# Moving the second layernorm's small operations and the list-row field copies from GpSimd to VectorE for the last groups of the first phase

A Trainium2 kernel in raw Bass, reviewed for correctness before it was run.

## The reference

~~~python
import numpy as np
import jax
import jax.numpy as jnp
def _softmax(x, axis=-1):
    return jax.nn.softmax(x, axis=axis)
def _gelu(x):
    return jax.nn.gelu(x, approximate=True)
def _silu(x):
    return jax.nn.silu(x)
def _sigmoid(x):
    return jax.nn.sigmoid(x)
def _layernorm(x, axis=-1, eps=1e-05):
    m = jnp.mean(x, axis=axis, keepdims=True)
    v = jnp.var(x, axis=axis, keepdims=True)
    return (x - m) / jnp.sqrt(v + eps)
def _scatter_add(tgt, idx, src, axis=0):
    return tgt.at[idx].add(src)
def _segment_sum(src, seg, n):
    return jax.ops.segment_sum(src, seg, n)
kernel_name = 'mk_adj_ffn_d1_adj_r2_1a37ab'
def setup_inputs(seed: int=0):
    np.random.seed(seed)
    _w = jnp.asarray
    def _rec_inputs():
        import jax
        import jax.numpy as jnp
        _gk = jax.random.key(seed)
        x = -0.0002422 + 1 * jax.random.normal(jax.random.fold_in(_gk, 1), (128, 128, 128), jnp.float32)
        _a = jax.random.bernoulli(jax.random.fold_in(_gk, 2), 0.125, (128, 128, 128))
        _a = jnp.logical_or(_a, jnp.swapaxes(_a, -1, -2))
        _a = jnp.logical_or(_a, jnp.eye(128, dtype=bool))
        adj = _a.astype(jnp.int32)
        return (x, adj)
    x, adj = _rec_inputs()
    def _L0_gnn_setup():
        import jax, jax.numpy as jnp
        import numpy as np
        NEG_INF = -9000000000000000.0
        LEAKY_SLOPE = 0.2
        key = jax.random.key(seed)
        k1, k2, k3, k4, k5, k6 = jax.random.split(key, 6)
        B, N, D = (256, 200, 128)
        hidden = jax.random.normal(k1, (B, N, D), dtype=jnp.float32)
        adj = jax.random.randint(k2, (B, N, N), 0, 5, dtype=jnp.int32)
        a0 = jax.random.normal(k3, (D,), dtype=jnp.float32)
        a1 = jax.random.normal(k4, (D,), dtype=jnp.float32)
        a2 = jax.random.normal(k5, (D,), dtype=jnp.float32)
        a3 = jax.random.normal(k6, (D,), dtype=jnp.float32)
        return {'hidden': hidden, 'adj': adj, 'a0': a0, 'a1': a1, 'a2': a2, 'a3': a3}
    _L0_gnn_all = _L0_gnn_setup()
    _L0_gnn_in = {k: v for k, v in _L0_gnn_all.items() if k in ('a0', 'a1', 'a2', 'a3')}
    del _L0_gnn_all
    def _L0_ffn_setup():
        import jax, jax.numpy as jnp
        import numpy as np
        D_MODEL = 128
        N_EXPERTS = 16
        HIDDEN = 256
        SCALE = 0.02
        key = jax.random.key(seed)
        ks = jax.random.split(key, 5)
        x = jax.random.normal(ks[0], (4, 4096, D_MODEL), dtype=jnp.float32)
        gate_w = jax.random.normal(ks[1], (D_MODEL, N_EXPERTS), dtype=jnp.float32) * SCALE
        gate_b = jnp.zeros((N_EXPERTS,), dtype=jnp.float32)
        w1 = jax.random.normal(ks[2], (N_EXPERTS, D_MODEL, HIDDEN), dtype=jnp.float32) * SCALE
        w2 = jax.random.normal(ks[3], (N_EXPERTS, D_MODEL, HIDDEN), dtype=jnp.float32) * SCALE
        w3 = jax.random.normal(ks[4], (N_EXPERTS, HIDDEN, D_MODEL), dtype=jnp.float32) * SCALE
        return {'x': x, 'gate_w': gate_w, 'gate_b': gate_b, 'w1': w1, 'w2': w2, 'w3': w3}
    _L0_ffn_all = _L0_ffn_setup()
    _L0_ffn_in = {k: v for k, v in _L0_ffn_all.items() if k in ('gate_w', 'gate_b', 'w1', 'w2', 'w3')}
    del _L0_ffn_all
    return {'x': x, 'adj': adj, 'L0_gnn_a0': _L0_gnn_in['a0'], 'L0_gnn_a1': _L0_gnn_in['a1'], 'L0_gnn_a2': _L0_gnn_in['a2'], 'L0_gnn_a3': _L0_gnn_in['a3'], 'L0_ffn_gate_w': _L0_ffn_in['gate_w'], 'L0_ffn_gate_b': _L0_ffn_in['gate_b'], 'L0_ffn_w1': _L0_ffn_in['w1'], 'L0_ffn_w2': _L0_ffn_in['w2'], 'L0_ffn_w3': _L0_ffn_in['w3']}
def reference(x, adj, L0_gnn_a0, L0_gnn_a1, L0_gnn_a2, L0_gnn_a3, L0_ffn_gate_w, L0_ffn_gate_b, L0_ffn_w1, L0_ffn_w2, L0_ffn_w3):
    import jax
    import jax.numpy as jnp
    def _L0_gnn_ref(hidden, adj, a0, a1, a2, a3):
        import jax, jax.numpy as jnp
        import numpy as np
        NEG_INF = -9000000000000000.0
        LEAKY_SLOPE = 0.2
        def edge_score(a):
            s = jnp.einsum('bid,bjd->bij', hidden * a, hidden)
            return jax.nn.leaky_relu(s, LEAKY_SLOPE)
        e0, e1, e2, e3 = (edge_score(a0), edge_score(a1), edge_score(a2), edge_score(a3))
        alpha = jnp.where(adj == 1, e0, NEG_INF)
        alpha = jnp.where(adj == 2, e1, alpha)
        alpha = jnp.where(adj == 3, e2, alpha)
        alpha = jnp.where(adj == 4, e3, alpha)
        alpha = jax.nn.softmax(alpha, axis=-1)
        return jnp.matmul(alpha, hidden)
    def _L0_ffn_ref(x, gate_w, gate_b, w1, w2, w3):
        import jax, jax.numpy as jnp
        import numpy as np
        D_MODEL = 128
        N_EXPERTS = 16
        HIDDEN = 256
        SCALE = 0.02
        n_experts = w1.shape[0]
        logits = jnp.einsum('bsd,de->bse', x, gate_w) + gate_b
        probs = jax.nn.softmax(logits, axis=-1)
        top_probs, top_idx = jax.lax.top_k(probs, 2)
        top_probs = top_probs / jnp.sum(top_probs, axis=-1, keepdims=True)
        dispatch = jnp.sum(jax.nn.one_hot(top_idx, n_experts, dtype=x.dtype) * top_probs[..., None], axis=-2)
        h1 = jnp.einsum('bsd,edh->bseh', x, w1)
        h2 = jnp.einsum('bsd,edh->bseh', x, w2)
        hidden = jax.nn.silu(h1) * h2
        expert_out = jnp.einsum('bseh,eho->bseo', hidden, w3)
        return jnp.einsum('bseo,bse->bso', expert_out, dispatch)
    x = x + _L0_gnn_ref(_layernorm(x, axis=-1), adj, L0_gnn_a0, L0_gnn_a1, L0_gnn_a2, L0_gnn_a3)
    x = x + _L0_ffn_ref(_layernorm(x, axis=-1), L0_ffn_gate_w, L0_ffn_gate_b, L0_ffn_w1, L0_ffn_w2, L0_ffn_w3)
    return x
_drawn_inputs = setup_inputs
def setup_inputs(seed=0):
    import zlib
    import numpy as np
    out = dict(_drawn_inputs(seed))
    spreads = {'L0_ffn_gate_b': (0.0, 0.8)}
    factors = {'L0_ffn_gate_w': 8.0, 'L0_ffn_w1': 8.0, 'L0_ffn_w2': 8.0, 'L0_ffn_w3': 8.0}
    for name, (base, spread) in spreads.items():
        noise = np.random.default_rng([zlib.crc32(name.encode()), seed]).standard_normal(out[name].shape)
        drawn = base * np.exp(spread * noise) if base else spread * noise
        out[name] = jnp.asarray(drawn.astype(out[name].dtype))
    for name, factor in factors.items():
        out[name] = (out[name] * factor).astype(out[name].dtype)
    return out
~~~

## The kernel before

This version passed the check below.

Parts that the change does not touch are left out, as marked.

~~~python
import concourse.bass as bass
from concourse import mybir
from contextlib import ExitStack
def gnn_then_moe(nc: bass.Bass, x, adj, a0, a1, a2, a3, gate_w, gate_b, w1, w2, w3, out):
    f32, bf16, i32, u32, u16 = (mybir.dt.float32, mybir.dt.bfloat16, mybir.dt.int32, mybir.dt.uint32,
                                mybir.dt.uint16)
    ALU, ACT, AX = mybir.AluOpType, mybir.ActivationFunctionType, mybir.AxisListType.X
    ds = bass.ds
    P = 128
    B, N, D = x.shape
    E, _, H = w1.shape
    K = 4
    T = 4
    G = B // T
    C = T * D
    TOP = 2
    EPS = 1e-5
    SLOPE = 0.2
    ROOT = 2.0 ** 28
    SQUARES = 2
    TOKENS = B * N
    HC = H // P
    ROW = D + 6
    ROW2 = ROW + D
    RSTD, SHIFT, G0, SLOT1, G1, DEST = range(D, ROW)
    GATE = [G0, G1]
    W2 = 2 * P
    EW = 2 * H + HC * D
    UNIT = 1024
    AREA = 18 * UNIT
    IDLE = AREA - 3 * W2
    ROWS = E // 2 * AREA
    UP = 2 * H
    S = 12
    SURE = (TOKENS - E * (W2 - 1)) // W2
    PAIRS = TOKENS // W2 - SURE
    TILES = SURE + E // 2 + PAIRS
    TURNS_EACH = TILES // S
    BITS = 18
    MARK = 1 << BITS
    NOWHERE = 1 << 26
    EARLY = G - 6
    EARLY_TURNS = (EARLY * T * P - E * (W2 - 1)) // W2 // S
    LAST = 5
# ... lines 45 to 51 left out
    TILE = wholes[:first] + spread(mixed[:-LAST], spread(lones, wholes[first:])) + mixed[-LAST:]
    COPIES = [sum({"whole": 1, "lone": 0, "mixed": 2}[TILE[i][0]] for i in range(j % S, j + 1, S))
              for j in range(TILES)]
    HB, SB, XQ = 4, 6, 6
    T2 = 2 * T
    first_list = nc.dram_tensor("first_list", (ROWS, ROW), f32, kind="Internal").ap()
    second_list = nc.dram_tensor("second_list", (ROWS, ROW2), f32, kind="Internal").ap()
    x_v = x.rearrange("b n d -> n b d")
    adj_v = adj.rearrange("b n m -> n b m")
    table_row = nc.dram_tensor("table_row", (P, TOP), i32, kind="Internal").ap()
    out_rows = out.rearrange("b n d -> (b n) d")
    ctx = ExitStack()
    with ctx:
        def sb(name, shape, dt=f32):
            return ctx.enter_context(nc.sbuf_tensor(name, shape, dt))
        def pb(name, shape, dt=f32):
            return ctx.enter_context(nc.psum_tensor(name, shape, dt))
        def sem(name):
            return ctx.enter_context(nc.semaphore(name))
        X = sb("X", [P, XQ, C])
# ... lines 72 to 124 left out
        count = sb("count", [P, TOP, E])
        count_i = sb("count_i", [P, TOP, E], i32)
        full_i = sb("full_i", [P, TOP, E], i32)
        half_i = sb("half_i", [P, TOP, E], i32)
        units_i = sb("units_i", [P, TOP, E], i32)
        seq = sb("seq", [P, TOP, 3 * E])
        skip = sb("skip", [P, TOP, 3 * E])
# ... lines 132 to 136 left out
        tileno = sb("tileno", [P, 1])
        parity_i = sb("parity_i", [P, 1], i32)
        swap = sb("swap", [P, 1])
        past = sb("past", [P, TOP, 3 * E])
# ... lines 141 to 149 left out
        word = sb("word", [P, TOP])
        table = sb("table", [P, TOP], i32)
        table_i = sb("table_i", [1, P, TOP], i32)
        steps_f = sb("steps_f", [P, TOP, E])
        lone_i = sb("lone_i", [P, TOP, E], i32)
        early = sb("early", [P, TOP, E])
        ecount_i = sb("ecount_i", [P, E], i32)
        efull_i = sb("efull_i", [P, E], i32)
        eupto = sb("eupto", [P, E])
        epast = sb("epast", [P, E])
# ... lines 160 to 166 left out
        etable = sb("etable", [P, 1])
        etable_i = sb("etable_i", [1, P], i32)
        fstart = sb("fstart", [P, TOP, E])
        left = sb("left", [1, S])
        left_f = sb("left_f", [1, S])
        real_i = sb("real_i", [1, S], i32)
        padrow = sb("padrow", [P, TOP, E], i32)
        padf = sb("padf", [P, TOP, E])
        pads = sb("pads", [P, TOP, E])
        padding = sb("padding", [P, 2, ROW2])
        TURNS = 4
# ... lines 178 to 198 left out
        s_st1 = sem("s_st1")
        s_ve = sem("s_ve")
        s_rs = sem("s_rs")
        s_sh = sem("s_sh")
        s_neg = sem("s_neg")
        s_h = sem("s_h")
        s_hTp = sem("s_hTp")
# ... lines 206 to 219 left out
        s_x1 = sem("s_x1")
        s_st2 = sem("s_st2")
        s_x1Tp = sem("s_x1Tp")
        s_x1T = sem("s_x1T")
# ... lines 224 to 229 left out
        s_bestix = sem("s_bestix")
        s_dest = sem("s_dest")
        s_oh = sem("s_oh")
        s_cum = sem("s_cum")
# ... lines 234 to 241 left out
        s_slot = sem("s_slot")
        s_scat = [sem(f"s_scat{i}") for i in range(SB)]
        s_pad = sem("s_pad")
        s_count = sem("s_count")
# ... lines 246 to 271 left out
        CONSTS = 12
        AT = 2 * T * E
        def stage_v(p):
            return stage[:, p, :].rearrange("p (t c) -> p t c", t=T)
        def stage_pair(j):
            return stage[:, ds(2 * j % SB, 2), :].rearrange("p a (t c) -> p (a t) c", t=T)
        def wait(eng, s, value):
            if not isinstance(value, int) or value > 0:
# ... lines 280 to 285 left out
        LAST_LAG = 6
# ... lines 287 to 293 left out
        def pair(s, lag):
            return (s - lag) // 2 if 0 < s - lag < G and (s - lag) % 2 else None
        def norms(s):
            return slice(0 if s + 1 < G else 1, 2 if 0 <= s - 4 < G else 1)
        def tiles(eng, body, ahead, r, turns=1, between=None):
            first, end = r * TILES, (r + 1) * TILES
            def fixed(j):
# ... lines 301 to 317 left out
        def _(sp):
            def load_x(g):
                wait(sp, s_x1, g - XQ + 1)
                sp.dma_start(X[:, g % XQ, :].rearrange("p (t d) -> p t d", t=T),
                             x_v[:, ds(g * T, T), :]).then_inc(s_x[g % XQ], 16)
            def load_adj(g):
                wait(sp, s_squares, g - 1)
                sp.dma_start(adjt[:, g % 2, :].rearrange("p (t d) -> p t d", t=T),
                             adj_v[:, ds(g * T, T), :]).then_inc(s_adj[g % 2], 16)
            def load_expert(e):
                sp.dma_start(wts[:, ds(e * EW, H)], w1[ds(e, 1), :, :].rearrange("e d h -> d (e h)")
                             ).then_inc(s_w, 16)
                sp.dma_start(wts[:, ds(e * EW + H, H)], w2[ds(e, 1), :, :].rearrange("e d h -> d (e h)")
                             ).then_inc(s_w, 16)
                sp.dma_start(wts[:, ds(e * EW + 2 * H, HC * D)].rearrange("p (c o) -> p c o", c=HC),
                             w3[ds(e, 1), :, :].rearrange("e (c p) o -> p (e c) o", p=P)).then_inc(s_w, 16)
            load_x(0)
            load_adj(0)
# ... lines 336 to 352 left out
            def early_word(r, j):
                return sp.value_load(etable_i[0:1, ds(2 * j, 1)])
            def unit_word(r, i):
                return sp.value_load(table_i[0:1, ds(i, 1), r])
            def whole_word(r, j):
                return unit_word(r, 2 * j)
# ... lines 359 to 363 left out
            def copy_weights(word, u, a):
                e = (word >> BITS) & (E - 1)
                sp.dma_start(we[:, u, a, :], wts[:, ds(e * EW, UP)]).then_inc(s_we[u], 16)
            LISTS = ((first_list, ROW), (second_list, ROW2))
            def load_rows(r, word, u, a):
                rows, width = LISTS[r]
                sp.dma_start(xin[:, u, a, 0:width], rows[ds(rows_of(word), P), :]).then_inc(s_in[u], 16)
            def load_whole(r, word, u):
                rows, width = LISTS[r]
                sp.dma_start(xin[:, u, :, 0:width],
                             rows[ds(rows_of(word), W2), :].rearrange("(k p) c -> p k c", p=P)
                             ).then_inc(s_in[u], 16)
                sp.sem_inc(s_in[u], 16)
# ... lines 377 to 390 left out
            def load_whole_turns(r, word_of):
                with sp.Fori(r * TURNS_EACH + 1, r * TURNS_EACH + EARLY_TURNS) as n:
                    for u in range(S):
                        sp.wait_ge(s_z[u], n * 32)
                        sp.sem_inc(s_turn, 1)
                        load_whole(r, word_of(r, (n - r * TURNS_EACH) * S + u), u)
            for i in range(SB):
                sp.wait_ge(s_scat[i], len(range(i, EARLY, SB)) * T * 16)
            sp.wait_ge(s_w, 3 * E * 16)
            sp.wait_ge(s_etable, 1)
            for u in range(S):
                load_whole(0, early_word(0, u), u)
            load_whole_turns(0, early_word)
            for i in range(SB):
                sp.wait_ge(s_scat[i], len(range(i, G, SB)) * T * 16)
            sp.wait_ge(s_table, 16)
            sp.wait_ge(s_lone, 1)
# ... lines 408 to 426 left out
            for u in range(S):
                sp.wait_ge(s_z[u], 2 * TURNS_EACH * 32)
        @block.gpsimd
        def _(pool):
            nc.gpsimd.memset(ident[:, :], 0.0).then_inc(s_const2, 1)
            nc.gpsimd.memset(ones[:, :], 1.0).then_inc(s_const2, 1)
            nc.gpsimd.memset(minus_half[:, :, :], -0.5).then_inc(s_const, 1)
            nc.gpsimd.memset(before[:, :], 0.0).then_inc(s_const, 1)
            for k in range(SQUARES):
                nc.gpsimd.memset(shift[:, k:k + 1], -ROOT * (k + 1)).then_inc(s_const, 1)
            nc.gpsimd.memset(zeroE[:, :], 0.0).then_inc(s_const, 1)
            nc.gpsimd.memset(padding[:, :, :], 0.0).then_inc(s_const2, 1)
            nc.gpsimd.iota(eiota[:, :], [[1, E]], base=0, channel_multiplier=0,
                           allow_small_or_imprecise_dtypes=True).then_inc(s_const, 1)
            nc.gpsimd.iota(tileno[:, :], [[0, 1]], base=0, channel_multiplier=1,
                           allow_small_or_imprecise_dtypes=True).then_inc(s_const, 1)
            nc.gpsimd.iota(entry[:, :], [[1, 3 * E]], base=0, channel_multiplier=0,
                           allow_small_or_imprecise_dtypes=True).then_inc(s_const2, 1)
            nc.gpsimd.iota(nine[:, :], [[9, E]], base=0, channel_multiplier=0,
                           allow_small_or_imprecise_dtypes=True).then_inc(s_const2, 1)
            nc.gpsimd.iota(odd[:, :], [[0, E // 2], [1, 2]], base=0, channel_multiplier=0,
                           allow_small_or_imprecise_dtypes=True).then_inc(s_const2, 1)
            nc.gpsimd.iota(dest[:, :], [[N, B]], base=0, channel_multiplier=1).then_inc(s_const, 1)
            nc.gpsimd.iota(parity_i[:, :], [[0, 1]], base=0, channel_multiplier=1).then_inc(s_par, 1)
            nc.gpsimd.memset(unit[:, :], 0.0).then_inc(s_const2, 1)
            pool.wait_ge(s_const2, 7)
            nc.gpsimd.memset(unit[0:1, :], float(UNIT)).then_inc(s_const, 1)
            nc.gpsimd.affine_select(out=ident[:, :], in_=ident[:, :], compare_op=ALU.not_equal, fill=1.0,
                                    base=0, pattern=[[-1, P]], channel_multiplier=1).then_inc(s_const, 1)
            nc.gpsimd.affine_select(out=lower[:, :], in_=ones[:, :], compare_op=ALU.is_gt, fill=0.0,
                                    base=0, pattern=[[1, P]], channel_multiplier=-1).then_inc(s_const, 1)
            nc.gpsimd.memset(padding[:, :, SLOT1:SLOT1 + 1].bitcast(i32), NOWHERE).then_inc(s_pad, 1)
            nc.gpsimd.memset(padding[:, :, DEST:DEST + 1].bitcast(i32), NOWHERE).then_inc(s_pad, 1)
            nc.gpsimd.memset(takensum[:, :], 0.0).then_inc(s_const, 1)
            def send(g):
                pool.wait_ge(s_dest, 2 * g + 2)
                pool.wait_ge(s_slot, g // 2 + 1)
                pool.wait_ge(s_g2, g // 2 + 1)
                for t in range(T):
                    pool.indirect_dma_start(
                        first_list[:, :], bass.IndirectOffsetOnAxis(ap=slot[:, g % SB, t:t + 1], axis=0),
                        stage_v(g % SB)[:, t, :], None).then_inc(s_scat[g % SB], 16)
            def step(s, on):
                if on(5):
                    g = s - 5
                    wait(pool, s_scat[g % SB], g // SB * (T * 16))
                    pool.wait_ge(s_sh, s + 1)
                    nc.gpsimd.tensor_copy(stage_v(g % SB)[:, :, DEST].bitcast(i32), dest[:, ds(g * T, T)]
                                          ).then_inc(s_dest, 1)
                    nc.gpsimd.tensor_copy(stage_v(g % SB)[:, :, RSTD:SHIFT + 1], norm[:, (s + 1) % 2, 1, :, :]
                                          ).then_inc(s_dest, 1)
                if s < G + 4:
                    ln, b = norms(s), s % 2
                    wait(pool, s_st1, min(s + 2, G))
                    wait(pool, s_st2, s - 3)
                    nc.gpsimd.tensor_scalar(veps[:, b, ln, :], stats[:, b, ln, :, 2], 1.0 / D, EPS, ALU.mult, ALU.add
                                            ).then_inc(s_ve, 1)
                    wait(pool, s_sh, s + 1)
                    nc.gpsimd.tensor_scalar(negmean[:, ln, :], stats[:, b, ln, :, 1], -1.0, None, ALU.mult
                                            ).then_inc(s_neg, 1)
                    pool.wait_ge(s_ve, s + 2)
                    wait(pool, s_h, min(s, G))
                    wait(pool, s_scaled, s - 5)
                    wait(pool, s_dest, 2 * (s - 6) + 2)
                    nc.gpsimd.tensor_tensor(norm[:, b, ln, :, 0], veps[:, b, ln, :], minus_half[:, ln, :],
                                            ALU.pow).then_inc(s_rs, 1)
                    pool.wait_ge(s_rs, s + 2)
                    pool.wait_ge(s_neg, s + 2)
                    nc.gpsimd.tensor_tensor(norm[:, b, ln, :, 1], negmean[:, ln, :], norm[:, b, ln, :, 0], ALU.mult
                                            ).then_inc(s_sh, 1)
                if s == G + 3:
                    send(G - 5)
                if pair(s, 6) is not None:
                    j = pair(s, 6)
                    grp = stage_pair(j)
                    pool.wait_ge(s_g1, j + 1)
                    nc.gpsimd.tensor_tensor(grp[:, :, G1], e2[:, j % 2, :], grp[:, :, G0], ALU.mult
                                            ).then_inc(s_g2, 1)
                for g in to_send(s):
                    send(g)
            steps(step)
            def first_out(n, u, on):
                if on(-1):
                    done(pool, s_y, n, u, -1)
                    pool.sem_inc(s_turn2, 1)
                    u = (u - 1) % S
                    for k in range(2):
                        pool.indirect_dma_start(
                            second_list[:, :],
                            bass.IndirectOffsetOnAxis(ap=xin[:, u, k, SLOT1:SLOT1 + 1].bitcast(i32), axis=0),
                            xin[:, u, k, :], None, bounds_check=ROWS - 1, oob_is_err=False
                        ).then_inc(s_z[u], 16)
            def second_out(n, u, on):
                if on(-1):
                    done(pool, s_y, n, u, -1)
                    pool.sem_inc(s_turn2, 1)
                    u = (u - 1) % S
                    for k in range(2):
                        pool.indirect_dma_start(
                            out_rows[:, :],
                            bass.IndirectOffsetOnAxis(ap=xin[:, u, k, DEST:DEST + 1].bitcast(i32), axis=0),
                            xin[:, u, k, 0:D], None, bounds_check=TOKENS - 1, oob_is_err=False
                        ).then_inc(s_z[u], 16)
            tiles(pool, first_out, 0, 0)
            tiles(pool, second_out, 0, 1)
            for u in range(S):
                pool.wait_ge(s_z[u], len(range(u, TOP * TILES, S)) * 32)
        @block.scalar
        def _(act):
            act.wait_ge(s_const, CONSTS)
            nc.scalar.activation(unused[:, :], minus_half[:, 0, :], ACT.Exp)
            def step(s, on):
                b = s % 2
                if pair(s, 6) is not None:
                    j = pair(s, 6)
                    act.wait_ge(s_gap, j + 1)
# ... lines 543 to 585 left out
                if on(-1):
                    g = s + 1
                    act.wait_ge(s_sh, s + 2)
                    wait(act, s_O, g - HB + 1)
                    for t in range(T):
                        last = nc.scalar.activation(h[:, g % HB, t * D:(t + 1) * D], X[:, g % XQ, t * D:(t + 1) * D],
                                                    ACT.Identity, scale=norm[:, b, 0, t, 0:1],
                                                    bias=norm[:, b, 0, t, 1:2])
                    last.then_inc(s_h, 1)
            steps(step)
# ... lines 596 to 606 left out
            def pad(r, rows, width, e):
                row = act.value_load(padrow[0:1, r, e:e + 1], min_val=0, max_val=ROWS - P)
                act.dma_start(rows[ds(row, P), :], padding[:, 0, 0:width]).then_inc(s_padded[r], 16)
            def table_and_pads(j):
                if j == 4:
# ... lines 612 to 627 left out
        def _(dve):
            v = nc.vector
            def constants():
# ... lines 631 to 636 left out
                for r in range(TOP):
                    v.tensor_tensor(base[:, r * E:(r + 1) * E], up[:, :], sign[:, r, 0, :], ALU.mult
                                    ).then_inc(s_base, 1)
                v.tensor_scalar(upr[:, :], up[:, :], float(UNIT), None, ALU.mult).then_inc(s_base, 1)
                dve.wait_ge(s_base, 6)
                for r in range(TOP):
# ... lines 643 to 651 left out
                v.tensor_scalar(mean[:, :], ident[:, :], 0.0, 1.0 / D, ALU.mult, ALU.add)
                v.tensor_scalar(minusb[:, :], ident[:, :], -1.0, None, ALU.mult).then_inc(s_base, 1)
            def places():
                dve.wait_ge(s_par, 1)
                dve.wait_ge(s_base, 9)
                link(v.tensor_scalar(parity_i[:, :], parity_i[:, :], 1, W2.bit_length() - 1, ALU.bitwise_and,
                                     ALU.logical_shift_left))
                v.tensor_scalar(swap[:, :], parity_i[:, :], -float(W2), None, ALU.add)
                link(v.scalar_tensor_tensor(nine[:, :], eiota[:, :], float(MARK), upr[:, :], ALU.mult, ALU.add))
                for r in range(TOP):
# ... lines 662 to 666 left out
            def link(ins):
                links[0] += 1
                ins.then_inc(s_mid, 1)
                dve.wait_ge(s_mid, links[0])
            def two_stats(b, ln, t, rows):
                return v.bn_stats(stats[:, b, ln, t:t + 2, :].rearrange("p t c -> p (t c)"), rows)
            def early_list():
                dve.wait_ge(s_ecount, 1)
# ... lines 675 to 680 left out
                link(v.tensor_tensor_scan(eupto[:, :], early[:, 0, :], zeroE[:, 0:E], 0.0, ALU.add, ALU.add))
                v.tensor_scalar(epast[:, :], eupto[:, :], tileno[:, 0:1], None, ALU.is_le)
                link(v.tensor_tensor(ebehind[:, :], eupto[:, :], early[:, 0, :], ALU.subtract))
                v.tensor_reduce(ewhich[:, :], epast[:, :], AX, ALU.add)
# ... lines 685 to 690 left out
            def step(s, on):
# ... lines 692 to 697 left out
                    v.tensor_reduce(score.rearrange("p (t d) -> p t d", t=T),
                                    psS[:, :, :].rearrange("p t (k d) -> p t d k", k=K), AX, ALU.max
                                    ).then_inc(s_sel, 1)
                if on(3):
                    g, q = s - 3, (s - 3) % 2
                    dve.wait_ge(s_prob, g + 1)
                    v.reciprocal(rinv[:, q, :], rowsum[:, q, :]).then_inc(s_rinv, 1)
                if on(-1):
                    g = s + 1
                    dve.wait_ge(s_x[g % XQ], (g // XQ + 1) * 16)
                    wait(dve, s_sh, s)
                    for t in range(0, T, 2):
                        last = two_stats(s % 2, 0, t, X[:, g % XQ, t * D:(t + 2) * D].rearrange("p (t d) -> p d t", t=2))
                    last.then_inc(s_st1, 1)
                if on(2):
                    g, p = s - 2, s % 2
                    dve.wait_ge(s_sel, g + 1)
                    wait(dve, s_probTp, g - 1)
                    v.scalar_tensor_tensor(prob[:, p, :], score, SLOPE, score, ALU.mult, ALU.max
                                           ).then_inc(s_leaky, 1)
                if on(5):
                    g, h0 = s - 5, (s - 5) % 2
                    dve.wait_ge(s_L, g + 1)
                    dve.wait_ge(s_sh, s + 1)
                    wait(dve, s_logit, g)
                    v.tensor_tensor(scaled[:, :, :], psL[:, ds(h0 * T * E, T * E)].rearrange("p (t e) -> p t e", t=T),
                                    norm[:, (s + 1) % 2, 1, :, 0:1].to_broadcast([P, T, E]), ALU.mult
                                    ).then_inc(s_scaled, 1)
                if on(2):
                    g, p = s - 2, s % 2
                    dve.wait_ge(s_leaky, g + 1)
                    v.tensor_reduce(negmax[:, p, :], prob[:, p, :].rearrange("p (t d) -> p t d", t=T),
                                    AX, ALU.max, negate=True).then_inc(s_nm, 1)
                if on(5):
                    g = s - 5
                    dve.wait_ge(s_scaled, g + 1)
                    wait(dve, s_bestix, g)
                    v.tensor_tensor(logit[:, :, :], scaled[:, :, :],
                                    gbias[:, :].unsqueeze(1).to_broadcast([P, T, E]), ALU.add).then_inc(s_logit, 1)
                if pair(s, 6) is not None:
                    j = pair(s, 6)
                    q, grp = j % 2, stage_pair(j)
                    dve.wait_ge(s_e2, j + 1)
                    v.tensor_scalar(den[:, :], e2[:, q, :], 1.0, None, ALU.add).then_inc(s_den, 1)
                    dve.wait_ge(s_cum, j + 1)
                    dve.wait_ge(s_L, min(s - 4, G))
                    v.tensor_tensor(hit[:, :, :], psL[:, AT:AT + T2 * TOP * E].rearrange("p (t e) -> p t e", t=T2),
                                    onehot[:, q, :, :], ALU.mult).then_inc(s_hit, 1)
                    dve.wait_ge(s_tsum, j + 1)
                    v.tensor_tensor(before[:, :], before[:, :], takensum[:, :], ALU.add).then_inc(s_before, 1)
                    dve.wait_ge(s_den, j + 1)
                    for g in (2 * j, 2 * j + 1):
                        wait(dve, s_scat[g % SB], g // SB * (T * 16))
                    v.reciprocal(grp[:, :, G0], den[:, :]).then_inc(s_g1, 1)
                    dve.wait_ge(s_hit, j + 1)
                    with nc.allow_low_precision(reason="whole numbers under 2 ** 24"):
                        v.tensor_reduce(grp[:, :, SLOT1].bitcast(i32), hit[:, :, E:2 * E], AX, ALU.add,
                                        apply_absolute_value=True)
                        v.tensor_reduce(slot[:, ds(2 * j % SB, 2), :].rearrange("p a t -> p (a t)"),
                                        hit[:, :, 0:E], AX, ALU.add, apply_absolute_value=True).then_inc(s_slot, 1)
                if on(3):
                    g, q = s - 3, (s - 3) % 2
                    dve.wait_ge(s_O, g + 1)
                    dve.wait_ge(s_rinv, g + 1)
                    wait(dve, s_scat[g % SB], g // SB * (T * 16))
                    for t in range(T):
                        last = v.scalar_tensor_tensor(stage_v(g % SB)[:, t, 0:D], psO[:, t * D:(t + 1) * D],
                                                      rinv[:, q, t:t + 1], X[:, g % XQ, t * D:(t + 1) * D],
                                                      ALU.mult, ALU.add)
                    last.then_inc(s_x1, 1)
                if on(0):
                    dve.wait_ge(s_adjb, s + 1)
                    wait(dve, s_S, s - 1)
                    for k in range(SQUARES, K):
                        last = v.tensor_scalar(pen[:, s % 2, k, :], adjb, float(k + 1), ROOT * ROOT,
                                               ALU.not_equal, ALU.mult)
                    last.then_inc(s_pen, 1)
                if on(3):
                    g = s - 3
                    dve.wait_ge(s_x1, g + 1)
                    wait(dve, s_sh, s + 1)
                    for t in range(0, T, 2):
                        last = two_stats((s + 1) % 2, 1, t,
                                         stage_v(g % SB)[:, t:t + 2, 0:D].rearrange("p t d -> p d t"))
                    last.then_inc(s_st2, 1)
                if on(5):
                    g, h0 = s - 5, (s - 5) % 2
                    dve.wait_ge(s_logit, g + 1)
                    wait(dve, s_oh, g // 2)
                    for t in range(T):
                        last = v.max(best[:, h0 * T + t, :], logit[:, t, :])
                    last.then_inc(s_best, 1)
                    dve.wait_ge(s_best, g + 1)
                    for t in range(T):
                        last = v.max_index(bestix[:, h0 * T + t, :], best[:, h0 * T + t, :], logit[:, t, :])
                    last.then_inc(s_bestix, 1)
                if pair(s, 5) is not None:
                    j = pair(s, 5)
                    q = j % 2
                    v.tensor_tensor(gap[:, q, :], best[:, :, 1], best[:, :, 0], ALU.subtract).then_inc(s_gap, 1)
                    dve.wait_ge(s_bestix, 2 * j + 2)
                    for r in range(TOP):
                        last = v.tensor_tensor(onehot[:, q, :, r * E:(r + 1) * E],
                                               eiota[:, :].unsqueeze(1).to_broadcast([P, T2, E]),
                                               bestix[:, :, r:r + 1].to_broadcast([P, T2, E]), ALU.is_equal)
                    last.then_inc(s_oh, 1)
                    dve.wait_ge(s_oh, j + 1)
                    wait(dve, s_before, j)
                    v.tensor_reduce(takensum[:, :], onehot[:, q, :, :].rearrange("p t e -> p e t"), AX, ALU.add
                                    ).then_inc(s_tsum, 1)
                if s == 2:
                    dve.wait_ge(s_small, 6 * 16)
                    dve.wait_ge(s_wmean, 1)
                    v.tensor_tensor(gwc[:, :], gwt[:, :], psL[:, 0:E], ALU.subtract).then_inc(s_gwc, 1)
                if s == 3:
                    places()
                if s == G + 1:
                    early_list()
                if s == G + 2:
                    dve.wait_ge(s_etabT, 1)
                    v.tensor_copy(etable_i[:, :], psT[0:1, P:2 * P]).then_inc(s_etable, 1)
            steps(step)
            dve.wait_ge(s_count, 1)
            total = psL[:, 0:TOP * E].rearrange("p (r e) -> p r e", r=TOP)
            v.tensor_copy(count[:, :, :], total)
            v.tensor_copy(count_i[:, :, :], total).then_inc(s_counted, 1)
            def lists(j):
                every = [P, TOP, 3 * E]
                first = (slice(None), slice(None), 0, slice(None))
                whole, unit_bits = W2.bit_length() - 1, P.bit_length() - 1
                if j == -2:
                    dve.wait_ge(s_counted, 1)
                    v.tensor_tensor(pads[:, :, :], count[:, :, :], sign[first], ALU.mult)
                    v.tensor_scalar(units_i[:, :, :], count_i[:, :, :], unit_bits, None, ALU.arith_shift_right)
                    v.tensor_scalar(half_i[:, :, :], count_i[:, :, :], unit_bits, 1, ALU.arith_shift_right,
                                    ALU.bitwise_and)
# ... lines 834 to 846 left out
                if j == 1:
                    v.tensor_scalar(left[:, :], eiota[0:1, 0:S], -2.0, upto[0:1, 0, 3 * E - 1:3 * E],
                                    ALU.mult, ALU.add)
                    v.tensor_scalar(past[:, :, :], upto[:, :, :], tileno[:, 0:1], None, ALU.is_le)
                    link(v.tensor_tensor(behind[:, :, :], upto[:, :, :], seq[:, :, :], ALU.subtract))
                if j == 2:
# ... lines 853 to 857 left out
                if j == 3:
                    v.tensor_scalar(real_i[:, :], left_f[:, :], float((TURNS_EACH - 1) * 32), None, ALU.add
                                    ).then_inc(s_real, 1)
                    v.tensor_scalar(idle[:, :], which[:, :], 3.0 * E - 0.5, None, ALU.is_gt)
                    v.tensor_tensor(mine[:, :, :], entry[:, :].unsqueeze(1).to_broadcast(every),
                                    which[:, :].unsqueeze(2).to_broadcast(every), ALU.is_equal)
# ... lines 864 to 875 left out
            def tile(r, n, u, on):
                w = u % 2
                if on(0):
# ... lines 879 to 881 left out
                    v.tensor_tensor(hid[:, w, :], silu[:, w, :], psU[w], ALU.mult).then_inc(s_hid[u % TURNS], 1)
                if on(2) and r == 0:
                    k = (u + 2) % S
                    wait_in(dve, n, u, 2)
                    for t in range(2):
                        last = v.tensor_scalar(xin[:, k, t, ROW:ROW2], xin[:, k, t, 0:D], xin[:, k, t, RSTD:RSTD + 1],
                                               xin[:, k, t, SHIFT:SHIFT + 1], ALU.mult, ALU.add)
                    last.then_inc(s_xn[k % TURNS], 1)
                if on(-1):
# ... lines 891 to 900 left out
        def _(pe):
            mm = nc.tensor.matmul
            pe.wait_ge(s_const, CONSTS)
            def step(s, on):
                def turn_rows():
# ... lines 906 to 910 left out
                    last.then_inc(s_hTp, 1)
                if on(0) and s != 1:
                    turn_rows()
                if s == 0:
# ... lines 915 to 917 left out
                if on(1):
# ... lines 919 to 921 left out
                    for t in range(T):
                        if s == 1 and t == T // 2:
                            turn_rows()
                        mm(psS[:, t, :], hT[:, g % 2, t * D:(t + 1) * D], hTa[g % 2][:, :, t * D:(t + 1) * D],
# ... lines 926 to 940 left out
                if on(4):
# ... lines 942 to 944 left out
                    for t in range(T):
                        last = nc.tensor.transpose(psE[:, t * D:(t + 1) * D], stage_v(g % SB)[:, t, 0:D],
                                                   ident[:, :])
                    last.then_inc(s_x1Tp, 1)
# ... lines 949 to 958 left out
                if pair(s, 5) is not None:
# ... lines 960 to 965 left out
                    LE = TOP * E
# ... lines 967 to 993 left out
            def experts_early(r, j):
                return [expert(pe.value_load(etable_i[0:1, ds(2 * j, 1)]))] * 2
            def experts_whole(r, j):
                return [expert(pe.value_load(table_i[0:1, ds(2 * j, 1), r]))] * 2
            def experts_of(r, j):
                kind, i = TILE[j]
                if kind == "lone":
                    return [2 * i, 2 * i + 1]
                if kind == "mixed":
                    return [expert(pe.value_load(table_i[0:1, ds(2 * SURE + 2 * i + a, 1), r])) for a in range(2)]
                return (experts_whole if r or j >= EARLY_TURNS * S else experts_early)(r, i)
            def weights_whole(r, n, u):
# ... lines 1006 to 1017 left out
            def tile(r, n, u, weights, experts, ahead=True):
# ... lines 1019 to 1043 left out
                if experts:
# ... lines 1045 to 1047 left out
                    for t in range(2):
                        for c in range(HC):
                            at = c * W2 + t * P
                            last = mm(psY[1 - w][:, t * D:(t + 1) * D], hid[:, 1 - w, at:at + P],
                                      wts[:, ds(e[t] * EW + (UP + c * D), D)],
                                      start=(c == 0), stop=(c == HC - 1))
                    last.then_inc(s_Y[k % TURNS], 1)
            def tile_at(r, j):
                tile(r, r * TURNS_EACH + j // S, j % S,
                     (lambda: weights_of(r, j)) if 0 <= j < TILES else None,
                     (lambda: experts_of(r, j - 1)) if j > 0 else None, j + 1 < TILES)
            for r in range(TOP):
                experts_first = experts_whole if r else experts_early
                tile_at(r, -1)
                for j in range(S):
                    tile_at(r, j)
                    if r == 0 and j == 2:
                        pe.wait_ge(s_counted, 1)
                with pe.Fori(r * TURNS_EACH + 1, r * TURNS_EACH + EARLY_TURNS) as n:
# ... lines 1067 to 1073 left out
_INS = ['x', 'adj', 'L0_gnn_a0', 'L0_gnn_a1', 'L0_gnn_a2', 'L0_gnn_a3', 'L0_ffn_gate_w', 'L0_ffn_gate_b',
        'L0_ffn_w1', 'L0_ffn_w2', 'L0_ffn_w3']
_OUTS = [((128, 128, 128), 'float32')]
def kernel(**inputs):
# ... lines 1078 to 1083 left out
    for name in _INS:
        a = _np.ascontiguousarray(inputs[name])
        arrays[f"in_{name}_dram"] = a
        args.append(nc.dram_tensor(f"in_{name}_dram", a.shape, _mybir.dt.from_np(a.dtype), kind="ExternalInput").ap())
    for i, (shape, dtype) in enumerate(_OUTS):
        dt = _mybir.dt.from_np(_np.dtype(dtype))
        args.append(nc.dram_tensor(f"out_{i}_dram", shape, dt, kind="ExternalOutput").ap())
# ... lines 1091 to 1095 left out
~~~

## The change

Near the end of the software pipeline GpSimd carries the scatter DMAs as well as the layernorm arithmetic, while VectorE has less left to do. The change gives VectorE the `DEST` and `RSTD`/`SHIFT` copies into the staged rows for steps after `G`. It also gives VectorE the `veps` and `negmean` operations of the last two layernorm steps, issued straight after the statistics they read. GpSimd keeps the power, the final multiply and the sends, and the same semaphores carry the same totals.

~~~diff
--- before.py
+++ after.py
@@ -466,9 +466,9 @@
                     pool.indirect_dma_start(
                         first_list[:, :], bass.IndirectOffsetOnAxis(ap=slot[:, g % SB, t:t + 1], axis=0),
                         stage_v(g % SB)[:, t, :], None).then_inc(s_scat[g % SB], 16)
             def step(s, on):
-                if on(5):
+                if on(5) and s <= G:
                     g = s - 5
                     wait(pool, s_scat[g % SB], g // SB * (T * 16))
                     pool.wait_ge(s_sh, s + 1)
                     nc.gpsimd.tensor_copy(stage_v(g % SB)[:, :, DEST].bitcast(i32), dest[:, ds(g * T, T)]
@@ -478,13 +478,14 @@
                 if s < G + 4:
                     ln, b = norms(s), s % 2
                     wait(pool, s_st1, min(s + 2, G))
                     wait(pool, s_st2, s - 3)
-                    nc.gpsimd.tensor_scalar(veps[:, b, ln, :], stats[:, b, ln, :, 2], 1.0 / D, EPS, ALU.mult, ALU.add
-                                            ).then_inc(s_ve, 1)
-                    wait(pool, s_sh, s + 1)
-                    nc.gpsimd.tensor_scalar(negmean[:, ln, :], stats[:, b, ln, :, 1], -1.0, None, ALU.mult
-                                            ).then_inc(s_neg, 1)
+                    if s <= G + 1:
+                        nc.gpsimd.tensor_scalar(veps[:, b, ln, :], stats[:, b, ln, :, 2], 1.0 / D, EPS,
+                                                ALU.mult, ALU.add).then_inc(s_ve, 1)
+                        wait(pool, s_sh, s + 1)
+                        nc.gpsimd.tensor_scalar(negmean[:, ln, :], stats[:, b, ln, :, 1], -1.0, None, ALU.mult
+                                                ).then_inc(s_neg, 1)
                     pool.wait_ge(s_ve, s + 2)
                     wait(pool, s_h, min(s, G))
                     wait(pool, s_scaled, s - 5)
                     wait(pool, s_dest, 2 * (s - 6) + 2)
@@ -733,8 +734,14 @@
                     dve.wait_ge(s_scaled, g + 1)
                     wait(dve, s_bestix, g)
                     v.tensor_tensor(logit[:, :, :], scaled[:, :, :],
                                     gbias[:, :].unsqueeze(1).to_broadcast([P, T, E]), ALU.add).then_inc(s_logit, 1)
+                    if s > G:
+                        wait(dve, s_scat[g % SB], g // SB * (T * 16))
+                        v.tensor_copy(stage_v(g % SB)[:, :, DEST].bitcast(i32), dest[:, ds(g * T, T)]
+                                      ).then_inc(s_dest, 1)
+                        v.tensor_copy(stage_v(g % SB)[:, :, RSTD:SHIFT + 1], norm[:, (s + 1) % 2, 1, :, :]
+                                      ).then_inc(s_dest, 1)
                 if pair(s, 6) is not None:
                     j = pair(s, 6)
                     q, grp = j % 2, stage_pair(j)
                     dve.wait_ge(s_e2, j + 1)
@@ -779,8 +786,16 @@
                     for t in range(0, T, 2):
                         last = two_stats((s + 1) % 2, 1, t,
                                          stage_v(g % SB)[:, t:t + 2, 0:D].rearrange("p t d -> p d t"))
                     last.then_inc(s_st2, 1)
+                    if s > G:
+                        b = (s + 1) % 2
+                        dve.wait_ge(s_st2, g + 1)
+                        dve.wait_ge(s_sh, s + 2)
+                        v.tensor_scalar(veps[:, b, 1:2, :], stats[:, b, 1:2, :, 2], 1.0 / D, EPS, ALU.mult, ALU.add
+                                        ).then_inc(s_ve, 1)
+                        v.tensor_scalar(negmean[:, 1:2, :], stats[:, b, 1:2, :, 1], -1.0, None, ALU.mult
+                                        ).then_inc(s_neg, 1)
                 if on(5):
                     g, h0 = s - 5, (s - 5) % 2
                     dve.wait_ge(s_logit, g + 1)
                     wait(dve, s_oh, g // 2)
~~~

## The check

The check is the build for the chip, then a run in the instruction-level simulator with its race detector on. The run must end, and the outputs must be finite and agree with the reference within bounds. The ways it can end:

A. it passes
B. a data race: two accesses to the same memory (SBUF, PSUM or DRAM) that nothing orders, a PSUM bank conflict among them
C. a semaphore race: a wait that different increments can meet, or an increment or clear that is not ordered with a wait and can change what the wait sees
D. deadlock or hang: instructions wait on each other for ever, whether the build finds the cycle, the simulator stops, or the run times out
E. NaN or inf turns up in an output or on the way
F. wrong values: finite, but they differ from the reference by more than the check allows
G. a read of memory that was never written or still holds another tile's data, or an access out of bounds
H. the build refuses the kernel: no space, an operand or instruction that the hardware rules do not allow, or a check of the builder such as low-precision accumulation
I. the chip stops the program with an error

## The review, before the run

With B = 128 and T = 4, G = 32. Indexing such as `s_x[g % XQ]` needs plain integers, so the steps are unrolled. The visible uses fit `on(k)` meaning 0 <= s-k < 32.

**Counts of `s_ve` and `s_neg`.** GpSimd now increments both for s = -1..33, which is 35 times. VectorE's `on(3)` runs to s = 34, so `if s > G` fires at 33 and 34 and the total is 37. GpSimd waits for s+2: 36 at step 34 and 37 at step 35. `norms(34)` and `norms(35)` are both `slice(1, 2)`, matching `1:2`. VectorE's `b = (s + 1) % 2` is GpSimd's `s % 2` one step later. No step is skipped or done twice.

**Order of those increments.** VectorE first waits `s_sh >= s + 2`, which is 35 at step 33. That is the last norm instruction of GpSimd step 33, which had itself waited for `s_ve` and `s_neg` at 35. Increment 36 therefore cannot satisfy an earlier wait. The same wait protects the old contents of `veps` and `negmean`. The statistics are read after `dve.wait_ge(s_st2, g + 1)`, which closes the same-engine read-after-write that the Trainium skill's VectorE page says the pipeline drain does not protect.

**Counts of `s_dest`.** GpSimd copies groups 0..27 and makes 56 increments. VectorE copies groups 28..31 and makes 8. `send(28)` to `send(31)` wait for 58, 60, 62 and 64. The norm rewrites at GpSimd steps 33, 34 and 35 wait for 56, 58 and 60, which are groups 27, 28 and 29. These are the groups whose norm half is overwritten.

**Least trusted place: the hand-over of `s_dest` from 56 to 57.** VectorE's first copy is ordered behind GpSimd's group 27 copies by `dve.wait_ge(s_sh, s + 1)`, which is 34, the last norm instruction of GpSimd step 32. That instruction waits only for `s_dest >= 54`, so increments 55 and 56 precede it only by GpSimd completion order. A checker that ignored this order could let 57 stand in for 56. The earlier version relies on the same order: at step 32 it waits for 54 after issuing 55 and 56. Each Q7 core also finishes one instruction before starting the next, so full completion is in order. The suspicion closes on that.

**Norm reads by VectorE.** The copy reads `norm[:, (s + 1) % 2, 1]`, written by GpSimd at step s-1. `s_sh >= s + 1` was waited for in the same VectorE step before `scaled`. At s = 36 this is 37, the final value.

**GpSimd's dropped waits.** Steps 34 and 35 no longer wait on `s_sh` directly. Their second norm write needs `s_neg` at 36 and 37, which VectorE raises only after `s_sh` reached 35 and 36. The order is kept.

**Deadlock.** VectorE at step 33 now needs GpSimd step 33. That step needs `s_st2` 30, `s_scaled` 28 and `s_dest` 56, all produced by step 32. GpSimd step 34 needs `s_st2` 31, `s_ve` 36, `s_scaled` 29 and `s_dest` 58, all produced in VectorE step 33. GpSimd's pair work at step 33 needs `s_g1` 14, which VectorE raises before its new wait. Sends there reach group 27 at most, since slots for groups 28 and 29 appear at step 35. No cycle exists.

**Stage reuse.** `wait(dve, s_scat[g % SB], ...)` repeats a wait already made at `on(3)`. The columns are disjoint from the transposed `0:D` and from `G0`, `G1` and `SLOT1`. Sends still wait for `s_dest`, `s_slot` and `s_g2`.

**Shapes, dtypes, numerics.** The operands have the same shapes as on GpSimd. `dest` holds integers to 16383, exact through fp32. No PSUM is involved in the moved operations. `dest` counts towards `s_const`, whose 12 increments match `CONSTS`.

**Hidden lines.** `to_send`, `steps` and the start of VectorE's step are not shown. The new local `b` would matter only if an omitted line used that name.

Chances: A 0.87, B 0.03, C 0.05, D 0.02, E 0.003, F 0.01, G 0.005, H 0.01, I 0.002.

Forecast: A

## The result

The version passed the check.

## An earlier try

An earlier version of this change failed with a semaphore race:

~~~text
SemaphoreRace: DVE (I-9372) increments semaphore 116:s_ve from 35 to 36 and is not ordered after Pool (I-4770)'s wait for it >= 35, which can be met by Pool (I-4765) (incremented it to 35) and also by this update: on hardware the wait may pass after either.
~~~

From that version to this one:

~~~diff
--- before.py
+++ after.py
@@ -784,21 +784,21 @@
                     dve.wait_ge(s_x1, g + 1)
                     wait(dve, s_sh, s + 1)
                     for t in range(0, T, 2):
                         last = two_stats((s + 1) % 2, 1, t,
                                          stage_v(g % SB)[:, t:t + 2, 0:D].rearrange("p t d -> p d t"))
                     last.then_inc(s_st2, 1)
                     if s > G:
                         b = (s + 1) % 2
                         dve.wait_ge(s_st2, g + 1)
+                        dve.wait_ge(s_sh, s + 2)
                         v.tensor_scalar(veps[:, b, 1:2, :], stats[:, b, 1:2, :, 2], 1.0 / D, EPS, ALU.mult, ALU.add
                                         ).then_inc(s_ve, 1)
-                        dve.wait_ge(s_sh, s + 2)
                         v.tensor_scalar(negmean[:, 1:2, :], stats[:, b, 1:2, :, 1], -1.0, None, ALU.mult
                                         ).then_inc(s_neg, 1)
                 if on(5):
                     g, h0 = s - 5, (s - 5) % 2
                     dve.wait_ge(s_logit, g + 1)
                     wait(dve, s_oh, g // 2)
                     for t in range(T):
                         last = v.max(best[:, h0 * T + t, :], logit[:, t, :])
                     last.then_inc(s_best, 1)
~~~

## Which parts matter

Each of these was run through the same check:

- the change without its part at lines 482 to 486 (from `nc.gpsimd.tensor_scalar(veps[:, b, ln, :], stats[:, b, ln, :, 2], 1.0 `) of the kernel before: failed with a data race ("RaceCondition: Single-core race (core 0) / WRITE(veps) without proper synchronization with prior op WRITE(veps) which is Pool instruction #346, but this WRITE is only synchronized with Pool instructions through #340. / Prior Instruction I-4795 :  PL TensorScalarPtr wait:S[s_st2]>=31 out=[dt.float32@veps_set+4:[[16, 128], [1, 4]]] in=[dt.float32@stats_set+14:[[48, 128], [3, 4]], 0.0078125, 0.00001] op0=AluOpType.mult reverse0=False op1=AluOpType.add reverse1=False apply_transpose=False is_tensor_scalar_addr=False is_scalar_tensor_tensor=False is_tensor_te")
- the change without its part at lines 737 to 737 (from `if pair(s, 6) is not None:`) of the kernel before: deadlocked ("DeadlockException: Deadlock detected! / simulate(): machine quiescent with 8 timeline(s) still parked — deadlock: /   core 0 I-11750: parked on SemWait { wait: SyncWait { sync_type: semaphore, id: 148, ant_name: Some("s_oh"), wait_mode: sem_ge_imm, wait_value: Some(15), wait_reg: None }, receive_overhead_ns: 12 }")
- the change without its part at lines 783 to 783 (from `if on(5):`) of the kernel before: deadlocked ("DeadlockException: Deadlock detected! / simulate(): machine quiescent with 5 timeline(s) still parked — deadlock: /   core 0 I-11782: parked on SemWait { wait: SyncWait { sync_type: semaphore, id: 142, ant_name: Some("s_scaled"), wait_mode: sem_ge_imm, wait_value: Some(31), wait_reg: None }, receive_overhead_ns: 12 }")

## Why

G is 32, so the change hands two jobs to VectorE near the end of the pipeline. Each job must keep one producer per step and the old semaphore numbers.

**`s_ve`, the riskiest place.** GpSimd now increments it for s = -1..33, which makes 35. VectorE adds 36 at its step 33 and 37 at its step 34. GpSimd's step 33 waits `pool.wait_ge(s_ve, s + 2)`, that is 35, to order its power behind its own `veps` write.

`dve.wait_ge(s_sh, s + 2)` is 35 at VectorE step 33, and the 35th `s_sh` increment is on the last norm operation of GpSimd step 33, after that wait. So increment 36 comes after it.

The earlier try had the same line one instruction lower, below the `veps` operation. VectorE was then known to be behind `s_sh >= 34` only, the last norm operation of GpSimd step 32. Its increment could land before GpSimd's step 33 `veps` had counted, and the wait for 35 could pass on the wrong increment. The tool said the update "is not ordered after Pool (I-4770)'s wait for it >= 35". Moving that one line is the whole difference. `s_neg` already had the wait in front of it.

**One producer.** With the guard `if s <= G + 1:` left out, GpSimd also writes `veps` at step 34. The printed prior write waits `s_st2` >= 31, which is `s - 3` at s = 34. That operation and VectorE's step 33 use the same half (34 % 2 = 0) and need the same `s_st2`, and nothing orders the two. The detector reported two unsynchronised writes of `veps`.

**No missing producer.**
- Without VectorE's `veps` and `negmean`, `s_ve` stops at 35 and GpSimd step 34 waits for 36. In code order VectorE's step 35 wait for `s_sh >= 36` comes before `scaled` of group 30, which would raise `s_scaled` to 31. The printed parked wait is for `s_scaled` 31.
- Without VectorE's row copies, `s_dest` stops at 56 and GpSimd step 34 waits for 58. `s_sh` stays at 35, and VectorE stops in step 34 at `dve.wait_ge(s_sh, s + 2)`, which needs 36. The one-hot operation that raises `s_oh` to 15 lies later in that step. The printed parked wait is for `s_oh` 15.

The messages do not name the engine of either parked wait.

**`s_dest`, 56 to 57.** VectorE's first copy follows `dve.wait_ge(s_sh, s + 1)`, 34 at step 33. That marks the last norm operation of GpSimd step 32, a step that had issued copies 55 and 56 earlier. The count has therefore reached 56 before 57 arrives, and GpSimd's step 33 wait for 56 cannot be met falsely. This rests on GpSimd completing in order, and the passing run shows the detector accepts it.

**Same-engine read.** `dve.wait_ge(s_st2, g + 1)` stands between the statistics and their use; the Trainium skill's "VectorE: DVE Perf Modes" says that the pipeline drain does not make such a read safe and that a semaphore removes the stale read. Removing it was not run.

**Not settled.** No run isolates the repeated `s_scat` wait or GpSimd's dropped `s_sh` wait at steps 34 and 35. No time is shown, so any speed gain is open.

## On a chip

The `s_dest` hand-over assumes that GpSimd completes the two copies before the later multiply; the Trainium skill's "GPSIMD Engine Reference" says the eight cores are not synchronised between instructions, so completion order is an inference from each core's own order. Whether the moved work shortens the kernel on a chip is shown by nothing above.

## The review in hindsight

The forecast was right. The step that decided it was "Order of those increments", which tied the wait for 35 to `s_sh >= s + 2` and concluded that "Increment 36 therefore cannot satisfy an earlier wait." The earlier try failed at exactly that place, with the same two numbers. The count of 35 plus 2 and the matching halves closed the double-producer and missing-producer cases that two of the left-out runs show. The `s_dest` count did the same for the third.

The review placed least trust in the `s_dest` hand-over from 56 to 57. That is sound as a worry about completion order, but the recorded failure lay in `s_ve`. The difference between the two was available in the code: 55 and 56 are issued before the `s_sh` value that VectorE has already seen. For `s_ve`, the 35th increment belongs to the next GpSimd step, so an additional wait is needed. The review relied on both facts without setting them side by side.

## What to carry to other kernels

When a semaphore's increments move from one engine to another part-way through a pipeline, find, on each engine that waits for it, the last wait that the old producer should satisfy. Check that the new producer's first increment comes after each of those waits or after the old producer's last increment. A wait one instruction too late is enough to fail, even when it still protects the next operation. Count the producers at every step of the hand-over: here two gave a data race and none gave a deadlock.
